# A change to a kernel

A Trainium2 kernel in raw Bass. Each change is traced through the code before it is run; then its result is given, and at the end why.

## The inputs

The reference program's inputs, by name, type and shape:

~~~text
x: float32 [6250, 128]
src: int32 [206250]
dst: int32 [206250]
edge_attr_16: float32 [206250, 16]
edge_attr_16_n2: float32 [206250, 16]
L0_gnn_weight: float32 [128, 128]
L0_gnn_bias: float32 [128]
L1_gnn_Wq: float32 [128, 64]
L1_gnn_Wang_k: float32 [128, 16]
L1_gnn_Wlin_k: float32 [128, 64]
L1_gnn_W1k: float32 [16, 64]
L1_gnn_b1k: float32 [64]
L1_gnn_W2k: float32 [64, 64]
L1_gnn_Wang_v: float32 [128, 16]
L1_gnn_Wlin_v: float32 [128, 128]
L1_gnn_W1v: float32 [16, 64]
L1_gnn_b1v: float32 [64]
L1_gnn_W2v: float32 [64, 128]
L1_gnn_Wdot: float32 [8, 8]
L1_gnn_Wout: float32 [128, 128]
~~~

## The kernel

This version passes the check below. Parts that the changes do not touch are left out, as marked.

~~~python
from contextlib import ExitStack
import numpy as np
import concourse.bass as bass
from concourse import mybir
F32 = mybir.dt.float32
BF16 = mybir.dt.bfloat16
F16 = mybir.dt.float16
I32 = mybir.dt.int32
F8 = mybir.dt.float8e4
FR = mybir.dt.float32r
U8 = mybir.dt.uint8
ALU = mybir.AluOpType
ACT = mybir.ActivationFunctionType
AX = mybir.AxisListType
P = 128
D = 128
DQ = 64
H = 8
EA = 16
HID = 64
GT = 4
GE = GT * P
HOPS = 5
ALPHA = 0.1
EPS = 1e-5
BIG = 2.0 ** 100
ROW = D + 2 * H
# ... lines 28 to 30 left out
WT = 8
# ... lines 32 to 35 left out
    held = eng.value_load(flag[0:1, 0:1], min_val=0, max_val=1)
# ... lines 37 to 39 left out
    held = {}
    def sem(name):
        if name not in held:
            held[name] = ctx.enter_context(nc.semaphore(name))
        return held[name]
# ... lines 45 to 63 left out
def program(nc, a, out):
    N = a["n_nodes"]
    NB = a["x"].shape[0] // P
    NP = NB * P
    TILES = a["src_cols"].shape[1]
    G = TILES // GT
# ... lines 70 to 73 left out
    parts = {kind: nc.dram_tensor(f"parts_{kind}", [2 * EA, G * GE], F32, kind="Internal").ap()
             for kind in ("sh", "ea")}
    x1_table = nc.dram_tensor("x1_table", [NP, D], F32, kind="Internal").ap()
    q_first = nc.dram_tensor("q_first", [G * GE + -(-NP // GE) * GE, DQ], F32, kind="Internal").ap()
    q_table = nc.dram_tensor("q_table", [NP, DQ], F32, kind="Internal").ap()
# ... lines 79 to 83 left out
    sums_table = nc.dram_tensor("sums_table", [G * GE, ROW], F32, kind="Internal").ap()
    next_table = nc.dram_tensor("next_table", [a["tile_dst"].shape[1], ROW], F32, kind="Internal").ap()
# ... lines 86 to 89 left out
    with ExitStack() as whole:
        def keep(name, shape, dt=F32):
            return whole.enter_context(nc.sbuf_tensor(name, shape, dt))
        ident = keep("ident", [P, P])
# ... lines 94 to 96 left out
        has_edges = keep("has_edges", [P, NB])
        x_res = keep("x_res", [P, NB, D])
        q_place = keep("q_place", [P, NB], I32)
        row_first = keep("row_first", [P, NB], I32)
        row_next = keep("row_next", [P, NB], I32)
# ... lines 102 to 105 left out
        spent = []
        find_crowded(nc, a, crowded, spent)
        sem = semaphores(nc, whole)
        build_by_lists(nc, sem, a, T_bytes, crowded, 0, same_row, ident, dinv, first_edge, last_edge, has_edges, NB, NP, G)
        build_adjacency(nc, sem, a, T_full, F32, parts, crowded, 1, q_first, same_row, ident, dinv, first_edge,
                        last_edge, has_edges, NB, NP, G, TRASH)
        locate_edges(nc, a, spent, ident, dinv, first_edge, last_edge, has_edges, by_place, dinv_s, src_s, fpos, q_place,
                     row_first, row_next, neg_table, keep_table, NB, G)
        with nc.sbuf_tensor("feats_hops", [P, NB, D], F32) as feats:
            propagate(nc, sem, a, T_bytes, crowded, 0, parts, q_first, ident, dinv_s, x_res, feats, by_block, NB, halves, G)
            propagate_full(nc, sem, a, as_matrix(T_full), crowded, 1, in_order["feats"], ident, dinv, x_res, feats, by_block, NB, halves)
# ... lines 117 to 126 stand in the diff
        def sb(name, shape, dt=F32):
            return ctx.enter_context(nc.sbuf_tensor("c_" + name, shape, dt))
        dst = sb("dst", [P, TILES], I32)
        later = sb("later", [P, TILES], I32)
# ... lines 131 to 137 left out
        spent.extend(held.num for held in (loaded, compared, joined))
        block = ctx.enter_context(nc.Block())
        @block.sync
        def _(sp):
            sp.dma_start(dst[:], a["dst"].rearrange("o (p t) -> (o p) t", p=P)).then_inc(loaded, 16)
            sp.dma_start(later[:], a["dst_later"].rearrange("o (p t) -> (o p) t", p=P)).then_inc(loaded, 16)
        @block.tensor
        def _(pe):
            pe.wait_ge(compared, 3)
            nc.tensor.matmul(over[:, 0:1], ones[:], most[:], start=True, stop=True).then_inc(joined, 1)
        @block.vector
        def _(dve):
            nc.vector.memset(ones[:], 1.0).then_inc(compared, 1)
            dve.wait_ge(loaded, 32)
            nc.vector.tensor_tensor(same[:], dst[:], later[:], ALU.is_equal).then_inc(compared, 1)
            dve.wait_ge(compared, 2)
            nc.vector.tensor_reduce(most[:], same[:], AX.X, ALU.max).then_inc(compared, 1)
            dve.wait_ge(joined, 1)
            nc.vector.tensor_scalar(crowded[:], over[:, 0:1], 0.5, None, ALU.is_gt).then_inc(compared, 1)
            dve.wait_ge(compared, 4)
def build_by_lists(nc, sem, a, T, flag, value, same_row, ident, dinv, first_edge, last_edge, has_edges, NB, NP, G):
    LO = NP // HI
# ... lines 160 to 162 left out
    BATCH = 32
    NBATCH = P // BATCH
    TILE = 8
    STAGE = 64
# ... lines 167 to 174 left out
    with ExitStack() as ctx:
        def sb(name, shape, kind=F32):
            return ctx.enter_context(nc.sbuf_tensor("lists_" + name, shape, kind))
# ... lines 178 to 199 left out
        rows = [sb(f"rows{s}", [P, 2, GE], I32) for s in range(2)]
# ... lines 201 to 214 left out
        staged = [sb(f"staged{s}", [P, STAGE // 2, LO], U8) for s in range(3)]
        deg = sb("deg", [P, NB])
        root = sb("root", [P, NB])
# ... lines 218 to 221 left out
        rows_ps = [ctx.enter_context(nc.psum_tensor(f"lists_rows_ps{r}", [P, 2, 512], F32)) for r in range(3)]
        turn_ps = [ctx.enter_context(nc.psum_tensor(f"lists_turn_ps{s}", [P, 512], F32)) for s in range(2)]
# ... lines 224 to 245 left out
        stored = [sem(f"stored{s}") for s in range(3)]
        fin = sem("fin")
        rooted = sem("rooted")
        block = ctx.enter_context(nc.Block())
# ... lines 250 to 360 left out
                def chain(ins):
                    done[0] += 1
                    ins.then_inc(dve_prep, 1)
                    dve.wait_ge(dve_prep, done[0])
# ... lines 365 to 476 left out
                def turn(m):
                    s = m % 2
                    pe.wait_ge(coded, m + 1)
                    if m >= 2:
                        pe.wait_ge(decoded, m - 1)
                    nc.tensor.transpose(turn_ps[s][:, 0:P], code[s][:].rearrange("p two e -> p (two e)"),
                                        ident[:]).then_inc(turned, 1)
# ... lines 484 to 521 left out
        def sb(name, shape, kind=F32):
            return ctx.enter_context(nc.sbuf_tensor(tag + name, shape, kind))
# ... lines 524 to 543 left out
        pause = sb("pause", [1, 1])
# ... lines 545 to 550 left out
        total = sb("total", [P, WT])
        whole = sb("whole", [P, WT], I32)
        part = sb("part", [P, WT])
# ... lines 554 to 565 left out
        before = sb("before", [P, NB])
        root = sb("root", [P, NB])
# ... lines 568 to 604 left out
        rooted = sem("rooted")
# ... lines 606 to 609 left out
        block = ctx.enter_context(nc.Block())
# ... lines 611 to 740 left out
                def chain(ins):
                    n_small[0] += 1
                    ins.then_inc(dve_prep, 1)
                    dve.wait_ge(dve_prep, n_small[0])
# ... lines 745 to 884 left out
    quads = [(b, min(4, NB - b)) for b in range(0, NB, 4)]
    NQ = len(quads)
# ... lines 887 to 893 left out
        def sb(name, shape, dt=F32):
            return ctx.enter_context(nc.sbuf_tensor(name, shape, dt))
# ... lines 896 to 907 left out
        x_in = sem("x_in")
# ... lines 909 to 923 left out
        scaled = sem("staged")
        summed = sem("summed")
        rounded = sem("part1")
        u_ready = sem("u_ready")
        block = ctx.enter_context(nc.Block())
# ... lines 929 to 1079 left out
        def _(pool):
            def body():
                nc.gpsimd.memset(zeros_q[:], 0.0).then_inc(zeros_set, 1)
            where(nc, pool, flag, value, body)
# ... lines 1084 to 1182 left out
    quads = [(b, min(4, NB - b)) for b in range(0, NB, 4)]
    NQ = len(quads)
    with ExitStack() as ctx:
        def sb(name, shape, dt=F32):
            return ctx.enter_context(nc.sbuf_tensor("full_" + name, shape, dt))
# ... lines 1188 to 1195 left out
        x_in = sem("x_in")
# ... lines 1197 to 1204 left out
        looped = sem("staged")
# ... lines 1206 to 1208 left out
        kept = sem("put_in_order")
        block = ctx.enter_context(nc.Block())
# ... lines 1211 to 1336 left out
def first_layer(nc, a, whole_sem, spent, NB, ident, x_res, feats, dinv, x1_table, q_out, q_place, q_table, G):
    Q = [(b, min(4, NB - b)) for b in range(0, NB, 4)]
    NQ = len(Q)
    with ExitStack() as ctx:
        def sb(name, shape, dt=F32):
            return ctx.enter_context(nc.sbuf_tensor(f"l0_{name}", shape, dt))
        def pair(name, shape):
            return [sb(f"{name}{s}", shape) for s in range(2)]
        def ps(name):
            return ctx.enter_context(nc.psum_tensor(f"l0_{name}", [P, 512], F32))
        def sem(name):
            held = ctx.enter_context(nc.semaphore(f"l0_{name}"))
            spent.append(held.num)
            return held
        w = sb("w", [D, D])
        eps = sb("eps", [P, 1])
        share = sb("share", [P, NB])
        bias_row = sb("bias_row", [P, D])
        f_t = pair("f_t", [D, 4, P])
        z = pair("z", [P, 4, D])
        stats = pair("stats", [P, 4, 6])
        mv = pair("mv", [P, 4, 2])
        sd = pair("sd", [P, 4])
        rs = pair("rs", [P, 4])
        x_t = pair("x_t", [D, 4, P])
        wq_t = sb("wq_t", [DQ, D])
        wdot = sb("wdot", [DQ, DQ])
        wqd = sb("wqd", [D, DQ])
        q_all = sb("q_all", [P, NB, DQ])
        middle = G // 2 * GE
        mid_dst = sb("mid_dst", [P, 1], I32)
# ... lines 1368 to 1370 left out
        mid_q = sb("mid_q", [P, DQ])
        f_ps = [ps("f_ps0"), ps("f_ps1")]
        y_ps = [ps("y_ps0"), ps("y_ps1")]
        x_ps = [ps("x_ps0"), ps("x_ps1")]
        q_ps = [ps("q_ps0"), ps("q_ps1")]
        w_in, wdot_clear, const, q_ready = sem("w_in"), sem("wdot_clear"), sem("const"), sem("q_ready")
        mid_in, mid_set, mid_stored = sem("mid_in"), sem("mid_set"), sem("mid_stored")
        mid_got = whole_sem("mid_got")
        shared, biased = sem("shared"), sem("biased")
        f_turned, f_copied, multiplied, summed = sem("f_turned"), sem("f_copied"), sem("multiplied"), sem("summed")
        measured, aggregated, rooted, inverted = sem("measured"), sem("aggregated"), sem("rooted"), sem("inverted")
        normalised, stored = sem("normalised"), sem("stored")
        x_turned, x_copied, q_done, q_kept, q_tabled = (sem("x_turned"), sem("x_copied"), sem("q_done"), sem("q_kept"),
                                                        sem("q_tabled"))
        q_scattered = whole_sem("q_scattered")
        block = ctx.enter_context(nc.Block())
# ... lines 1387 to 1429 left out
            def turn(q):
                if q >= 2:
                    pe.wait_ge(f_copied, q - 1)
                for j in range(Q[q][1]):
                    tr = nc.tensor.transpose(f_ps[q % 2][:, j * P:(j + 1) * P], feats[:, Q[q][0] + j, :], ident[:])
                tr.then_inc(f_turned, 1)
            def multiply(q):
                pe.wait_ge(f_copied, q + 1)
                if q >= 2:
                    pe.wait_ge(summed, q - 1)
                for j in range(Q[q][1]):
                    mm = nc.tensor.matmul(y_ps[q % 2][:, j * D:(j + 1) * D], f_t[q % 2][:, j, :], w[:], start=True, stop=True)
                mm.then_inc(multiplied, 1)
            def turn_x(q):
                pe.wait_ge(normalised, q + 1)
                if q >= 2:
                    pe.wait_ge(x_copied, q - 1)
                for j in range(Q[q][1]):
                    tr = nc.tensor.transpose(x_ps[q % 2][:, j * P:(j + 1) * P], x_res[:, Q[q][0] + j, :], ident[:])
                tr.then_inc(x_turned, 1)
# ... lines 1450 to 1473 left out
            def copy_f(q):
                act.wait_ge(f_turned, q + 1)
                if q >= 2:
                    act.wait_ge(multiplied, q - 1)
                nc.scalar.copy(f_t[q % 2][:, 0:Q[q][1], :], cols(f_ps[q % 2], q)).then_inc(f_copied, 1)
            def root(q):
                n = Q[q][1]
                act.wait_ge(aggregated, q + 1)
                nc.scalar.activation(sd[q % 2][:, 0:n], mv[q % 2][:, 0:n, 1], ACT.Sqrt, bias=eps[:, 0:1]).then_inc(rooted, 1)
            def copy_x(q):
                act.wait_ge(x_turned, q + 1)
                if q >= 2:
                    act.wait_ge(q_done, q)
                nc.scalar.copy(x_t[q % 2][:, 0:Q[q][1], :], cols(x_ps[q % 2], q)).then_inc(x_copied, 1)
            def keep_q(q):
                n = Q[q][1]
                act.wait_ge(q_done, q + 2)
                nc.scalar.copy(quad(q_all, q), q_ps[q % 2][:, 0:n * DQ].rearrange("p (j c) -> p j c", c=DQ)).then_inc(q_kept, 1)
# ... lines 1492 to 1505 left out
        def _(dve):
# ... lines 1507 to 1512 left out
            def measure(q):
# ... lines 1514 to 1518 left out
                for j in range(n):
                    last = nc.vector.scalar_tensor_tensor(
# ... lines 1521 to 1524 left out
                for j in range(n):
                    last = nc.vector.bn_stats(stats[s][:, j, :], z[s][:, j, :])
                last.then_inc(measured, 1)
                dve.wait_ge(measured, q + 1)
                for j in range(n):
                    last = nc.vector.bn_aggr(mv[s][:, j, :], stats[s][:, j, :])
                last.then_inc(aggregated, 1)
            def normalise(q):
# ... lines 1533 to 1537 left out
                for j in range(n):
                    last = nc.vector.tensor_scalar(x_res[:, b + j, :], z[s][:, j, :], mv[s][:, j, 0:1], rs[s][:, j:j + 1],
                                                   ALU.subtract, ALU.mult)
                last.then_inc(normalised, 1)
            for q in range(NQ + 1):
                if q < NQ:
                    measure(q)
                if q >= 1:
                    normalise(q - 1)
                if q == 1:
                    dve.wait_ge(mid_in, 16)
                    nc.vector.tensor_scalar(mid_low[:], mid_dst[:], P - 1, None, ALU.bitwise_and).then_inc(mid_set, 1)
                    nc.vector.tensor_scalar(mid_high[:], mid_dst[:], 7, None, ALU.logical_shift_right).then_inc(mid_set, 1)
                    dve.wait_ge(mid_set, 2)
# ... lines 1552 to 1800 stand in the diff
    C = a["chain_dst"].shape[1]
    B = a["tile_dst"].shape[1] // P
    with ExitStack() as ctx:
        def sb(name, shape, dt=F32):
            return ctx.enter_context(nc.sbuf_tensor(f"s_{name}", shape, dt))
# ... lines 1806 to 1822 left out
        turned = [ctx.enter_context(nc.psum_tensor(f"s_turned{c}", [P, 512], F32)) for c in range(4)]
# ... lines 1824 to 1833 left out
        steps = ctx.enter_context(nc.semaphore("s_steps"))
        small = ctx.enter_context(nc.semaphore("s_small"))
        kept = ctx.enter_context(nc.semaphore("s_kept"))
        stored = ctx.enter_context(nc.semaphore("s_stored"))
# ... lines 1838 to 1840 left out
        spent.extend(held.num for held in (tiles_in, chain_in, counted, steps, small, kept, stored, scanned, turn_done, copied, src_in,
                                              place_set, ordered_done, src_set, *out_done, *back_in))
        block = ctx.enter_context(nc.Block())
        quads = [(b, min(4, B - b)) for b in range(0, B, 4)]
# ... lines 1845 to 1863 left out
        def _(pool):
            nc.gpsimd.iota(iota_i[:], [[1, P]], base=0, channel_multiplier=0).then_inc(counted, 1)
# ... lines 1866 to 1877 left out
        def _(act):
            for n, into in enumerate((dinv_s, q_place)):
                act.wait_ge(ordered_done, n + 1)
                nc.scalar.copy(into[:], order_ps[n][:, 0:NB]).then_inc(copied, 1)
            for n, (b0, size) in enumerate(quads):
                act.wait_ge(turn_done, n + 1)
                nc.scalar.copy(fpos[:, b0 * P:(b0 + size) * P], turned[n][:, 0:size * P]).then_inc(copied, 1)
            act.wait_ge(copied, len(quads) + 2)
# ... lines 1886 to 1888 left out
            def chain(ins):
                done[0] += 1
                ins.then_inc(small, 1)
                dve.wait_ge(small, done[0])
# ... lines 1893 to 1943 left out
def edge_attention(nc, a, whole_sem, spent, parts, x1_table, src_ix, q_first, same_row, neg_table, keep_table, sums_table, ident,
                   fpos, G):
    N = G // 2
    BATCH = 4
    before = list(spent)
    spent.clear()
    NBATCH = -(-N // BATCH)
    LAG = 7
# ... lines 1952 to 1954 left out
    with ExitStack() as ctx:
        def sb(name, shape, dt=F32):
            return ctx.enter_context(nc.sbuf_tensor(f"e_{name}", shape, dt))
        def pair(name, shape, dt=F32):
            return [sb(f"{name}{s}", shape, dt) for s in range(2)]
        def sem(name):
            held = ctx.enter_context(nc.semaphore(f"e_{name}"))
            spent.append(held.num)
            return held
# ... lines 1964 to 1975 left out
        by_head = sb("by_head", [P, 2 * H])
# ... lines 1977 to 1984 left out
        x_t = pair("x_t", [P, 2, GE])
# ... lines 1986 to 1997 left out
        weight = sb("weight", [P, 2 * P])
# ... lines 1999 to 2009 left out
        w_in = sem("w_in")
# ... lines 2011 to 2013 left out
        const = sem("const")
# ... lines 2015 to 2021 left out
        stored = sems("stored")
# ... lines 2023 to 2030 left out
        block = ctx.enter_context(nc.Block())
        n_w = 16 * 12
        def group(i, g):
            return g * N + i
        def on(i):
            return 0 <= i < N
# ... lines 2037 to 2345 left out
        def _(dve):
# ... lines 2347 to 2432 left out
            for i in ITERATIONS:
# ... lines 2434 to 2441 left out
                if on(j):
                    finish_values(i, j)
                if chain_at(i) is not None:
                    find_most(chain_at(i))
                if chain_at(i - 1) is not None:
# ... lines 2447 to 2455 stand in the diff
    B = next_table.shape[0] // P
    W = B * P
    PART = HALF * GT
    with ExitStack() as ctx:
        def sb(name, shape, dt=F32):
# ... lines 2461 to 2466 stand in the diff
        start = sb("start", [P, TILES], I32)
        later = sb("later", [P, TILES], I32)
        link = sb("link", [P, TILES + 1])
        apart = sb("apart", [H, TILES + 1])
# ... lines 2471 to 2474 left out
        dens = sb("dens", [H, TILES])
        run_dens = sb("run_dens", [H, W])
        ones = sb("ones", [H, D])
# ... lines 2478 to 2500 stand in the diff
            return t[0:rows_, at:at + PART].rearrange("c (p t) -> c t p", t=GT)
        def by_part(ps, rows_):
            return ps[0:rows_, 0:PART].rearrange("c (t p) -> c t p", t=GT)
        @block.sync
        def _(sp):
            clear_spent(sp, spent)
            sp.dma_start(heads[0:HALF, :, :, :].rearrange("p h k r -> p h (k r)"),
                         sums_table.rearrange("(h p r) c -> p h (r c)", h=2, p=HALF)[:, :, 0:K * ROW]
# ... lines 2509 to 2518 stand in the diff
            nc.gpsimd.memset(sums[:, TILES:W], 0.0).then_inc(const, 1)
            nc.gpsimd.memset(run_dens[:, TILES:W], 0.0).then_inc(const, 1)
            nc.gpsimd.memset(most[:, TILES:W], -BIG).then_inc(const, 1)
            pool.wait_ge(const, 4)
            per = D // H
            nc.gpsimd.affine_select(out=spread[:], in_=ones[:], compare_op=ALU.is_ge, fill=0.0, base=0,
                                    pattern=[[1, D]], channel_multiplier=-per).then_inc(const, 1)
# ... lines 2526 to 2540 stand in the diff
            def turn(ps, n, c0, c1, done):
                g, half = sets[n]
                for t in range(GT):
                    tr = nc.tensor.transpose(ps[0:c1 - c0, t * HALF:(t + 1) * HALF],
                                             heads[0:HALF, half, g * GT + t, c0:c1], ident[0:HALF, 0:HALF])
                tr.then_inc(done, 1)
# ... lines 2547 to 2561 left out
            for c, src in enumerate((most, run_dens)):
                for b in range(B):
                    tr = nc.tensor.transpose(head_ps[c][:, b * H:(b + 1) * H], src[:, b * P:(b + 1) * P],
                                             ident[0:H, 0:H])
                tr.then_inc(back_heads, 1)
            pe.wait_ge(scaled, 4)
            for n, (b0, size) in enumerate(quads):
                for j in range(size):
# ... lines 2570 to 2575 stand in the diff
                act.wait_ge(dens_turned, n + 1)
                nc.scalar.copy(in_order(dens, H, n), by_part(head_ps[n], H)).then_inc(dens_kept, 1)
            for n in range(4):
                act.wait_ge(sums_turned, n + 1)
                nc.scalar.copy(in_order(sums, P, n), by_part(sum_ps[n], P)).then_inc(sums_kept, 1)
            act.wait_ge(steps, 3)
            nc.scalar.activation(top[:], drop[:], ACT.Exp).then_inc(fell, 1)
            for c in range(2):
                act.wait_ge(back_heads, c + 1)
                nc.scalar.copy(next_rows[:, :, D + c * H:D + (c + 1) * H],
                               head_ps[c][:, 0:B * H].rearrange("p (b h) -> p b h", h=H)).then_inc(rows_kept, 1)
            for n, (b0, size) in enumerate(quads):
# ... lines 2588 to 2596 stand in the diff
            nc.vector.tensor_tensor(link[:, 1:TILES + 1], start[:], later[:], ALU.is_equal).then_inc(flags, 1)
            nc.vector.memset(link[:, 0:1], 0.0).then_inc(flags, 1)
            dve.wait_ge(flags, 2)
# ... lines 2600 to 2619 left out
            for n in range(4):
                dve.wait_ge(spread_done, n + 1)
                at = slice(n * PART, (n + 1) * PART)
                nc.vector.tensor_tensor(sums[:, at], sum_ps[n][:, 0:PART], sums[:, at], ALU.mult).then_inc(steps, 1)
# ... lines 2624 to 2655 stand in the diff
    from concourse.bass_utils import run_bass_kernel_spmd as _run
    n_nodes, n_edges = inputs["x"].shape[0], inputs["src"].shape[0]
    np_rows = (n_nodes // P + 1) * P
    padded = -(-n_edges // (2 * WE)) * 2 * WE
    def rows(v, n):
        return np.concatenate([v, np.zeros((n - v.shape[0],) + v.shape[1:], v.dtype)])
    fill = np.full(padded - n_edges, n_nodes, np.int32)
    src = np.concatenate([np.asarray(inputs["src"], np.int32), fill])
    dst = np.concatenate([np.asarray(inputs["dst"], np.int32), fill])
# ... lines 2665 to 2712 left out
~~~

## The check

Each version is built for the chip and then run in the instruction-level simulator with its race detector on. The run must end, and the outputs must be finite and agree with the reference within bounds. A version can fail by a data race, a semaphore race, a deadlock, NaN or inf, wrong values, a read of memory that it has not written, or a refusal by the build. The simulator fills memory that was never written with NaN and refuses most reads of bytes that still belong to an earlier tile. The race detector takes semaphore waits and drains, with what follows from them, as order. Queue order serves between TensorE's matmuls and transposes, except in the row-tile case below; on another engine it does not order a compute instruction's write after an earlier compute instruction's read, whatever the distance. It also counts as data races, when nothing orders them, two engines on one PSUM bank and 32-partition quadrant, reads included; two matmuls from different row tiles of one tiling mode into one bank and quadrant; and two Pool instructions in which different Q7 cores both read or both write the same 16 partitions, the cores being counted from each operand's start partition. A wait on an engine's compute instruction covers its earlier compute instructions. Most reads of SBUF or PSUM bytes last written under another tensor's name are refused, padding included.

## Change 1, to the kernel above

~~~diff
--- before.py
+++ after.py
@@ -117,10 +117,7 @@
             first_layer(nc, a, sem, spent, NB, ident, x_res, feats, dinv_s, x1_table, q_first, q_place, q_table, G)
         edge_attention(nc, a, sem, spent, parts, x1_table, src_s, q_first, same_row, neg_table, keep_table, sums_table, ident,
                        fpos, G)
-        with nc.sbuf_tensor("feats_edges", [P, NB, D], F32) as feats:
-            attention_output(nc, a, sem, spent, sums_table, next_table, x1_table, ident, row_first, row_next, has_edges, x_res, feats,
-                             NB, G)
-            node_layer(nc, sem, spent, "l1", NB, N, ident, x_res, feats, a["Wout"], None, out, None, None, None, None, G)
+        last_layer(nc, a, sem, spent, sums_table, next_table, x1_table, ident, row_first, row_next, has_edges, x_res, out, NB, N, G)
 def find_crowded(nc, a, crowded, spent):
     TILES = a["dst"].shape[1] // P
     with ExitStack() as ctx:
@@ -1552,249 +1549,6 @@
                     nc.vector.scalar_tensor_tensor(out=mid_ix[:], in0=mid_low[:], scalar=float(NB), in1=mid_high[:],
                                                    op0=ALU.mult, op1=ALU.add).then_inc(mid_set, 1)
             dve.wait_ge(normalised, NQ)
-def node_layer(nc, whole_sem, spent, tag, NB, N, ident, x_res, feats, weight, bias, out, a, q_out, q_place, q_table, G):
-    with ExitStack() as ctx:
-        def sb(name, shape, dt=F32):
-            return ctx.enter_context(nc.sbuf_tensor(f"{tag}_{name}", shape, dt))
-        def pair(name, shape):
-            return [sb(f"{name}{s}", shape) for s in range(2)]
-        def ps(name):
-            return ctx.enter_context(nc.psum_tensor(f"{tag}_{name}", [P, 512], F32))
-        def sem(name):
-            held = ctx.enter_context(nc.semaphore(f"{tag}_{name}"))
-            spent.append(held.num)
-            return held
-        with_q = q_out is not None
-        w = sb("w", [D, D])
-        eps = sb("eps", [P, 1])
-        stage = pair("stage", [P, D])
-        f_t = pair("f_t", [D, P])
-        z = pair("z", [P, D])
-        stats = pair("stats", [P, 6])
-        mv = pair("mv", [P, 2])
-        sd = pair("sd", [P, 1])
-        rs = pair("rs", [P, 1])
-        normed = pair("normed", [P, D])
-        pause = sb("pause", [1, 1])
-        tps = [ps("tps0"), ps("tps1")]
-        yps = [ps("yps0"), ps("yps1")]
-        if bias is not None:
-            bias_row = sb("bias_row", [P, D])
-        if with_q:
-            x_t = pair("x_t", [D, P])
-            wq_t = sb("wq_t", [DQ, D])
-            wdot = sb("wdot", [DQ, DQ])
-            wqd = sb("wqd", [D, DQ])
-            q_all = sb("q_all", [P, NB, DQ])
-            middle = G // 2 * GE
-            mid_dst = sb("mid_dst", [P, 1], I32)
-            mid_q = sb("mid_q", [P, DQ])
-            tqs = [ps("tqs0"), ps("tqs1")]
-            qps = [ps("qps0"), ps("qps1")]
-        w_in = sem("w_in")
-        const = sem("const")
-        if bias is not None:
-            biased = sem("biased")
-        staged = sem("staged")
-        f_turned = sem("f_turned")
-        f_copied = sem("f_copied")
-        multiplied = sem("multiplied")
-        summed = sem("summed")
-        steps = sem("steps")
-        aggregated = sem("aggregated")
-        rooted = sem("rooted")
-        inverted = sem("inverted")
-        normalised = sem("normalised")
-        kept = sem("kept")
-        stored = sem("stored")
-        if with_q:
-            x_turned = sem("x_turned")
-            x_copied = sem("x_copied")
-            q_done = sem("q_done")
-            q_kept = sem("q_kept")
-            q_stored = whole_sem("q_scattered")
-            q_tabled = sem("q_tabled")
-            mid_in = sem("mid_in")
-            mid_got = whole_sem("mid_got")
-            mid_stored = sem("mid_stored")
-        block = ctx.enter_context(nc.Block())
-        LAG = 3
-        def over_blocks(eng, step):
-            peeled = LAG + 3
-            pairs = max(0, (NB - peeled) // 2)
-            for i in range(min(peeled, NB + LAG)):
-                step(i, i % 2)
-            if pairs:
-                with eng.Fori(peeled // 2, peeled // 2 + pairs) as k:
-                    step(k * 2, 0)
-                    step(k * 2 + 1, 1)
-            for i in range(peeled + 2 * pairs, NB + LAG):
-                step(i, i % 2)
-        def on(i, lag):
-            return not isinstance(i, int) or 0 <= i - lag < NB
-        def later(b):
-            return not isinstance(b, int) or b >= 2
-        n_w = 16 * (1 + (bias is not None) + (1 + H) * with_q)
-        @block.sync
-        def _(sp):
-            sp.dma_start(w[:], weight).then_inc(w_in, 16)
-            if bias is not None:
-                sp.dma_start(bias_row[:], bias.to_broadcast([P, D])).then_inc(w_in, 16)
-            if with_q:
-                sp.dma_start(wq_t[:], a["wq_t"]).then_inc(w_in, 16)
-                sp.wait_ge(const, 2)
-                for h in range(H):
-                    e = DQ // H
-                    sp.dma_start(wdot[h * e:(h + 1) * e, h * e:(h + 1) * e], a["Wdot"]).then_inc(w_in, 16)
-                sp.dma_start(mid_dst[:], a["dst"][:, middle:middle + 1].to_broadcast([P, 1])).then_inc(mid_in, 16)
-                sp.wait_ge(q_kept, NB)
-                sp.dma_start(q_table.rearrange("(b p) q -> p b q", p=P), q_all[:]).then_inc(q_tabled, 16)
-            sp.wait_ge(kept, NB)
-            whole, rest = divmod(N, P)
-            if with_q:
-                sp.dma_start(out, x_res[:]).then_inc(stored, 16)
-                sp.wait_ge(mid_got, 16)
-                sp.wait_ge(q_stored, 16 * NB)
-                sp.dma_start(q_out[middle:middle + 1, :], mid_q[0:1, :]).then_inc(mid_stored, 16)
-                sp.wait_ge(stored, 16)
-                sp.wait_ge(mid_stored, 16)
-            else:
-                sp.dma_start(out[0:whole * P, :].rearrange("(b p) d -> p b d", p=P),
-                             x_res[:, 0:whole, :]).then_inc(stored, 16)
-                if rest:
-                    sp.dma_start(out[whole * P:N, :], x_res[0:rest, whole, :]).then_inc(stored, 16)
-                sp.wait_ge(stored, 16 + 16 * (rest > 0))
-        @block.gpsimd
-        def _(pool):
-            nc.gpsimd.memset(eps[:], EPS).then_inc(const, 1)
-            if with_q:
-                nc.gpsimd.memset(wdot[:], 0.0).then_inc(const, 1)
-            def step(b, s):
-                if not on(b, 0):
-                    return
-                if later(b):
-                    pool.wait_ge(f_turned, b - 1)
-                nc.gpsimd.tensor_copy(stage[s][:], feats[:, bass.ds(b, 1), :].rearrange("p o d -> p (o d)")
-                                      ).then_inc(staged, 1)
-            over_blocks(pool, step)
-            if with_q:
-                pool.wait_ge(q_kept, NB)
-                for b in range(NB):
-                    nc.gpsimd.indirect_dma_start(
-                        q_out, bass.IndirectOffsetOnAxis(ap=q_place[:, b:b + 1], axis=0),
-                        q_all[:, b, :], None).then_inc(q_stored, 16)
-                pool.wait_ge(mid_in, 16)
-                pool.wait_ge(q_tabled, 16)
-                nc.gpsimd.indirect_dma_start(
-                    mid_q[:], None, q_table,
-                    bass.IndirectOffsetOnAxis(ap=mid_dst[:, 0:1], axis=0)).then_inc(mid_got, 16)
-                pool.wait_ge(q_stored, 16 * NB)
-        @block.tensor
-        def _(pe):
-            pe.wait_ge(w_in, n_w)
-            if with_q:
-                nc.tensor.matmul(qps[1][:, 0:DQ], wq_t[:], wdot[:], start=True, stop=True).then_inc(q_done, 1)
-            extra = 1 if with_q else 0
-            def turn(b, s):
-                pe.wait_ge(staged, b + 1)
-                if later(b):
-                    pe.wait_ge(f_copied, b - 1)
-                nc.tensor.transpose(tps[s][:, 0:P], stage[s][:], ident[:]).then_inc(f_turned, 1)
-            def multiply(b, s):
-                pe.wait_ge(f_copied, b + 1)
-                if later(b):
-                    pe.wait_ge(summed, b - 1)
-                nc.tensor.matmul(yps[s][:, 0:D], f_t[s][:], w[:], start=True, stop=True).then_inc(multiplied, 1)
-            def turn_x(b, s):
-                pe.wait_ge(normalised, b + 1)
-                if later(b):
-                    pe.wait_ge(x_copied, b - 1)
-                nc.tensor.transpose(tqs[s][:, 0:P], normed[s][:], ident[:]).then_inc(x_turned, 1)
-            def queries(b, s):
-                pe.wait_ge(x_copied, b + 1)
-                pe.wait_ge(q_kept, b - 1) if later(b) else pe.wait_ge(const, 3)
-                nc.tensor.matmul(qps[s][:, 0:DQ], x_t[s][:], wqd[:], start=True, stop=True).then_inc(q_done, 1)
-            def step(i, s):
-                if on(i, 0):
-                    turn(i, s)
-                if on(i, 1):
-                    multiply(i - 1, 1 - s)
-                if with_q and on(i, 2):
-                    turn_x(i - 2, s)
-                if with_q and on(i, 3):
-                    queries(i - 3, 1 - s)
-            over_blocks(pe, step)
-        @block.scalar
-        def _(act):
-            act.wait_ge(const, 1)
-            if with_q:
-                act.wait_ge(q_done, 1)
-                nc.scalar.copy(wqd[:], qps[1][:, 0:DQ]).then_inc(const, 1)
-            def copy_f(b, s):
-                act.wait_ge(f_turned, b + 1)
-                if later(b):
-                    act.wait_ge(multiplied, b - 1)
-                nc.scalar.copy(f_t[s][:], tps[s][:, 0:P]).then_inc(f_copied, 1)
-            def root(b, s):
-                act.wait_ge(aggregated, b + 1)
-                nc.scalar.activation(sd[s][:], mv[s][:, 1:2], ACT.Sqrt, bias=eps[:, 0:1]).then_inc(rooted, 1)
-            def copy_x(b, s):
-                act.wait_ge(x_turned, b + 1)
-                if later(b):
-                    act.wait_ge(q_done, b)
-                nc.scalar.copy(x_t[s][:], tqs[s][:, 0:P]).then_inc(x_copied, 1)
-            def keep_q(b, s):
-                act.wait_ge(q_done, b + 2)
-                nc.scalar.copy(q_all[:, bass.ds(b, 1), :].rearrange("p o d -> p (o d)"),
-                               qps[s][:, 0:DQ]).then_inc(q_kept, 1)
-            def step(i, s):
-                if on(i, 0):
-                    copy_f(i, s)
-                if on(i, 1):
-                    root(i - 1, 1 - s)
-                if with_q and on(i, 2):
-                    copy_x(i - 2, s)
-                if with_q and on(i, 3):
-                    keep_q(i - 3, 1 - s)
-            over_blocks(act, step)
-        @block.vector
-        def _(dve):
-            if bias is not None:
-                dve.wait_ge(w_in, 32)
-                dve.wait_ge(w_in, n_w)
-                nc.vector.tensor_tensor(x_res[:], x_res[:],
-                                        bias_row[:].unsqueeze(1).to_broadcast([P, NB, D]),
-                                        ALU.add).then_inc(biased, 1)
-                dve.wait_ge(biased, 1)
-            def of_block(b):
-                return x_res[:, bass.ds(b, 1), :].rearrange("p o d -> p (o d)")
-            def measure(b, s):
-                dve.wait_ge(multiplied, b + 1)
-                if later(b):
-                    dve.wait_ge(kept, b - 1)
-                nc.vector.tensor_tensor(z[s][:], yps[s][:, 0:D], of_block(b), ALU.add).then_inc(summed, 1)
-                dve.wait_ge(summed, b + 1)
-                nc.vector.bn_stats(stats[s][:], z[s][:]).then_inc(steps, 1)
-                dve.wait_ge(steps, b + 1)
-                nc.vector.memset(pause[:], 0.0)
-                nc.vector.bn_aggr(mv[s][:], stats[s][:]).then_inc(aggregated, 1)
-            def normalise(b, s):
-                dve.wait_ge(rooted, b + 1)
-                nc.vector.reciprocal(rs[s][:], sd[s][:]).then_inc(inverted, 1)
-                dve.wait_ge(inverted, b + 1)
-                if with_q and later(b):
-                    dve.wait_ge(x_turned, b - 1)
-                nc.vector.tensor_scalar(normed[s][:], z[s][:], mv[s][:, 0:1], rs[s][:, 0:1],
-                                        ALU.subtract, ALU.mult).then_inc(normalised, 1)
-                nc.vector.tensor_scalar(of_block(b), z[s][:], mv[s][:, 0:1], rs[s][:, 0:1],
-                                        ALU.subtract, ALU.mult).then_inc(kept, 1)
-            def step(i, s):
-                if on(i, 1):
-                    measure(i - 1, 1 - s)
-                if on(i, 2):
-                    normalise(i - 2, s)
-            over_blocks(dve, step)
-            dve.wait_ge(kept, NB)
 def locate_edges(nc, a, spent, ident, dinv, first_edge, last_edge, has_edges, by_place, dinv_s, src_s, fpos, q_place, row_first,
                  row_next, neg_table, keep_table, NB, G):
     N = G // 2
@@ -2447,9 +2201,13 @@
                     add_weights(chain_at(i - 1))
                 if on(i):
                     keys(i)
-def attention_output(nc, a, whole_sem, spent, sums_table, next_table, x1_table, ident, row_first, row_next, has_edges, x_res, feats,
-                     NB, G):
+def last_layer(nc, a, whole_sem, spent, sums_table, next_table, x1_table, ident, row_first, row_next, has_edges, x_res, out,
+               NB, nodes, G):
     N = G // 2
+    Q = [(b, min(4, NB - b)) for b in range(0, NB, 4)]
+    NQ = len(Q)
+    PARTS = [(b, min(8, NB - b)) for b in range(0, NB, 8)]
+    NPARTS = len(PARTS)
     TILES = G * GT
     K = 2 * GT
     HALF = N // 2
@@ -2461,6 +2219,8 @@
             return ctx.enter_context(nc.sbuf_tensor(f"o_{name}", shape, dt))
         def sem(name):
             return ctx.enter_context(nc.semaphore(f"o_{name}"))
+        def pair(name, shape):
+            return [sb(f"{name}{s}", shape) for s in range(2)]
         rows = sb("rows", [P, NB, ROW])
         more = sb("more", [P, NB, ROW])
         heads = sb("heads", [P, 2, K, ROW])
@@ -2478,23 +2238,36 @@
         spread = sb("spread", [H, D])
         next_rows = sb("next_rows", [P, B, ROW])
         peak = sb("peak", [P, NB, H])
-        fall = [sb(f"fall{n}", [P, NB, H]) for n in range(2)]
-        scale = fall
-        part = [peak, sb("part", [P, NB, H])]
-        total, inverse = part
+        fall = sb("fall", [P, 2, NB, H])
+        scale = [fall[:, n, :, :] for n in range(2)]
+        share = [sb(f"share{n}", [P, NB, H]) for n in range(2)]
+        w = sb("w", [D, D])
+        eps = sb("eps", [P, 1])
+        f_t = pair("f_t", [D, 4, P])
+        z = pair("z", [P, 4, D])
+        stats = pair("stats", [P, 4, 6])
+        mv = pair("mv", [P, 4, 2])
+        sd = pair("sd", [P, 4])
+        rs = pair("rs", [P, 4])
         sum_ps = [ctx.enter_context(nc.psum_tensor(f"o_sum_ps{n}", [P, 512], F32)) for n in range(4)]
         head_ps = [ctx.enter_context(nc.psum_tensor(f"o_head_ps{n}", [P, 512], F32)) for n in range(4)]
-        first_got, next_got = whole_sem("first_got"), whole_sem("next_got")
+        first_got, next_got = whole_sem("first_got"), [whole_sem(f"next_got{p}") for p in range(NPARTS)]
         heads_in, start_in, table_out = sem("heads_in"), sem("start_in"), sem("table_out")
         const, flags = sem("const"), sem("flags")
         most_turned, dens_turned, sums_turned = sem("most_turned"), sem("dens_turned"), sem("sums_turned")
         tops_kept, dens_kept, sums_kept = sem("tops_kept"), sem("dens_kept"), sem("sums_kept")
         steps, fell, spread_done, scaled, scanned = sem("steps"), sem("fell"), sem("spread_done"), sem("scaled"), sem("scanned")
         back, back_heads, rows_kept = sem("back"), sem("back_heads"), sem("rows_kept")
-        merged, exped, x_in = sem("merged"), sem("exped"), sem("x_in")
+        fallen, chained, exped, x_in = sem("fallen"), sem("chained"), sem("exped"), sem("x_in")
+        w_in, merged, normalised, stored = sem("w_in"), sem("merged"), sem("normalised"), sem("stored")
+        f_turned, f_copied, multiplied, summed = sem("f_turned"), sem("f_copied"), sem("multiplied"), sem("summed")
+        measured, aggregated, rooted, inverted = sem("measured"), sem("aggregated"), sem("rooted"), sem("inverted")
+        f_ps, y_ps = sum_ps[0:2], sum_ps[2:4]
         block = ctx.enter_context(nc.Block())
         sets = [(g, half) for g in range(2) for half in range(2)]
         quads = [(b, min(4, B - b)) for b in range(0, B, 4)]
+        of_part = [[q for q, (b, n) in enumerate(Q) if p0 <= b < p0 + size] for p0, size in PARTS]
+        part_of = [p for p in range(NPARTS) for q in of_part[p]]
         def in_order(t, rows_, n):
             g, half = sets[n]
             at = (g * N + half * HALF) * GT
@@ -2509,10 +2282,20 @@
                          ).then_inc(heads_in, 16)
             sp.dma_start(start[:], a["tile_start"].to_broadcast([P, TILES])).then_inc(start_in, 16)
             sp.dma_start(later[:], a["tile_later"].to_broadcast([P, TILES])).then_inc(start_in, 16)
+            sp.dma_start(w[:], a["Wout"]).then_inc(w_in, 16)
             sp.dma_start(x_res[:], x1_table.rearrange("(p b) d -> p b d", b=NB)).then_inc(x_in, 16)
             sp.wait_ge(rows_kept, len(quads) + 2)
             sp.dma_start(next_table.rearrange("(b p) r -> p b r", p=P), next_rows[:]).then_inc(table_out, 16)
-            sp.wait_ge(x_in, 16)
+            for q, (b, n) in enumerate(Q):
+                sp.wait_ge(normalised, q + 1)
+                whole = min(n, nodes // P - b)
+                if whole > 0:
+                    sp.dma_start(out[b * P:(b + whole) * P, :].rearrange("(j p) d -> p j d", p=P),
+                                 x_res[:, b:b + whole, :]).then_inc(stored, 16)
+                if whole < n and nodes > (b + whole) * P:
+                    sp.dma_start(out[(b + whole) * P:nodes, :],
+                                 x_res[0:nodes - (b + whole) * P, b + whole, :]).then_inc(stored, 16)
+            sp.wait_ge(stored, 16 * sum((b < nodes // P) + (b <= nodes // P < b + n and nodes % P > 0) for b, n in Q))
         @block.gpsimd
         def _(pool):
             nc.gpsimd.memset(ones[:], 1.0).then_inc(const, 1)
@@ -2526,15 +2309,18 @@
             pool.wait_ge(const, 5)
             nc.gpsimd.affine_select(out=spread[:], in_=spread[:], compare_op=ALU.is_ge, fill=0.0, base=per - 1,
                                     pattern=[[-1, D]], channel_multiplier=per).then_inc(const, 1)
+            nc.gpsimd.memset(eps[:], EPS).then_inc(const, 1)
+            pool.wait_ge(heads_in, 16)
             for b in range(NB):
                 nc.gpsimd.indirect_dma_start(
                     rows[:, b, :], None, sums_table,
                     bass.IndirectOffsetOnAxis(ap=row_first[:, b:b + 1], axis=0)).then_inc(first_got, 16)
             pool.wait_ge(table_out, 16)
-            for b in range(NB):
-                nc.gpsimd.indirect_dma_start(
-                    more[:, b, :], None, next_table,
-                    bass.IndirectOffsetOnAxis(ap=row_next[:, b:b + 1], axis=0)).then_inc(next_got, 16)
+            for p, (b0, size) in enumerate(PARTS):
+                for b in range(b0, b0 + size):
+                    nc.gpsimd.indirect_dma_start(
+                        more[:, b, :], None, next_table,
+                        bass.IndirectOffsetOnAxis(ap=row_next[:, b:b + 1], axis=0)).then_inc(next_got[p], 16)
         @block.tensor
         def _(pe):
             pe.wait_ge(heads_in, 16)
@@ -2570,6 +2356,25 @@
                     tr = nc.tensor.transpose(sum_ps[n][:, j * P:(j + 1) * P], sums[:, (b0 + j) * P:(b0 + j + 1) * P],
                                              ident[:])
                 tr.then_inc(back, 1)
+            pe.wait_ge(w_in, 16)
+            pe.wait_ge(rows_kept, len(quads) + 2)
+            for q in range(NQ + 1):
+                if q < NQ:
+                    b0, n = Q[q]
+                    pe.wait_ge(merged, part_of[q] + 1)
+                    if q >= 2:
+                        pe.wait_ge(f_copied, q - 1)
+                    for j in range(n):
+                        tr = nc.tensor.transpose(f_ps[q % 2][:, j * P:(j + 1) * P], rows[:, b0 + j, 0:D], ident[:])
+                    tr.then_inc(f_turned, 1)
+                if q >= 1:
+                    pe.wait_ge(f_copied, q)
+                    if q >= 3:
+                        pe.wait_ge(summed, q - 2)
+                    for j in range(Q[q - 1][1]):
+                        mm = nc.tensor.matmul(y_ps[(q - 1) % 2][:, j * D:(j + 1) * D], f_t[(q - 1) % 2][:, j, :], w[:],
+                                              start=True, stop=True)
+                    mm.then_inc(multiplied, 1)
         @block.scalar
         def _(act):
             for n in range(4):
@@ -2588,9 +2393,26 @@
                 act.wait_ge(back, n + 1)
                 nc.scalar.copy(next_rows[:, b0:b0 + size, 0:D],
                                sum_ps[n][:, 0:size * P].rearrange("p (b d) -> p b d", d=D)).then_inc(rows_kept, 1)
-            for n in range(2):
-                act.wait_ge(merged, 2 + n)
-                nc.scalar.activation(scale[n][:], fall[n][:], ACT.Exp).then_inc(exped, 1)
+            act.wait_ge(const, 7)
+            for p in range(NPARTS + 1):
+                if p < NPARTS:
+                    b0, size = PARTS[p]
+                    act.wait_ge(fallen, p + 1)
+                    nc.scalar.activation(fall[:, :, b0:b0 + size, :], fall[:, :, b0:b0 + size, :], ACT.Exp).then_inc(exped, 1)
+                if p >= 1:
+                    for q in of_part[p - 1]:
+                        n = Q[q][1]
+                        act.wait_ge(aggregated, q + 1)
+                        nc.scalar.activation(sd[q % 2][:, 0:n], mv[q % 2][:, 0:n, 1], ACT.Sqrt,
+                                             bias=eps[:, 0:1]).then_inc(rooted, 1)
+                if p < NPARTS:
+                    for q in of_part[p]:
+                        n = Q[q][1]
+                        act.wait_ge(f_turned, q + 1)
+                        if q >= 2:
+                            act.wait_ge(multiplied, q - 1)
+                        nc.scalar.copy(f_t[q % 2][:, 0:n, :],
+                                       f_ps[q % 2][:, 0:n * P].rearrange("p (j c) -> p j c", c=P)).then_inc(f_copied, 1)
         @block.vector
         def _(dve):
             dve.wait_ge(start_in, 32)
@@ -2624,32 +2446,77 @@
             dve.wait_ge(steps, 7)
             nc.vector.tensor_tensor_scan(out=sums[:, TILES - 1::-1], data0=link[:, TILES:0:-1], data1=sums[:, TILES - 1::-1],
                                          initial=0.0, op0=ALU.mult, op1=ALU.add).then_inc(scaled, 4)
-            def of_head(v):
-                return v[:].unsqueeze(3).to_broadcast([P, NB, H, D // H])
-            def by_head(v):
-                return v[:, :, 0:D].rearrange("p b (h c) -> p b h c", h=H)
             done = [0]
             def chain(ins):
                 done[0] += 1
-                ins.then_inc(merged, 1)
-                dve.wait_ge(merged, done[0])
+                ins.then_inc(chained, 1)
+                dve.wait_ge(chained, done[0])
+            def find_falls(p):
+                b0, size = PARTS[p]
+                at = slice(b0, b0 + size)
+                dve.wait_ge(next_got[p], 16 * size)
+                chain(nc.vector.tensor_tensor(peak[:, at, :], rows[:, at, D:D + H], more[:, at, D:D + H], ALU.max))
+                nc.vector.tensor_tensor(fall[:, 0, at, :], rows[:, at, D:D + H], peak[:, at, :], ALU.subtract)
+                nc.vector.tensor_tensor(fall[:, 1, at, :], more[:, at, D:D + H], peak[:, at, :], ALU.subtract).then_inc(fallen, 1)
+            def merge(p):
+                b0, size = PARTS[p]
+                at = slice(b0, b0 + size)
+                dve.wait_ge(exped, p + 1)
+                nc.vector.tensor_tensor(share[0][:, at, :], rows[:, at, D + H:ROW], scale[0][:, at, :], ALU.mult)
+                chain(nc.vector.tensor_tensor(share[1][:, at, :], more[:, at, D + H:ROW], scale[1][:, at, :], ALU.mult))
+                chain(nc.vector.tensor_tensor(share[0][:, at, :], share[0][:, at, :], share[1][:, at, :], ALU.add))
+                chain(nc.vector.reciprocal(share[1][:, at, :], share[0][:, at, :]))
+                chain(nc.vector.tensor_tensor(share[1][:, at, :], share[1][:, at, :],
+                                              has_edges[:, at].unsqueeze(2).to_broadcast([P, size, H]), ALU.mult))
+                nc.vector.tensor_tensor(scale[0][:, at, :], scale[0][:, at, :], share[1][:, at, :], ALU.mult)
+                chain(nc.vector.tensor_tensor(scale[1][:, at, :], scale[1][:, at, :], share[1][:, at, :], ALU.mult))
+                for n, src in enumerate((rows, more)):
+                    last = nc.vector.tensor_tensor(
+                        src[:, at, 0:D].rearrange("p b (h c) -> p b h c", h=H),
+                        src[:, at, 0:D].rearrange("p b (h c) -> p b h c", h=H),
+                        scale[n][:, at, :].unsqueeze(3).to_broadcast([P, size, H, D // H]), ALU.mult)
+                chain(last)
+                nc.vector.tensor_tensor(rows[:, at, 0:D], rows[:, at, 0:D], more[:, at, 0:D], ALU.add).then_inc(merged, 1)
+            def measure(q):
+                b, n = Q[q]
+                s = q % 2
+                dve.wait_ge(multiplied, q + 1)
+                if q >= 2:
+                    dve.wait_ge(normalised, q - 1)
+                nc.vector.tensor_tensor(z[s][:, 0:n, :], y_ps[s][:, 0:n * D].rearrange("p (j d) -> p j d", d=D),
+                                        x_res[:, b:b + n, :], ALU.add).then_inc(summed, 1)
+                dve.wait_ge(summed, q + 1)
+                for j in range(n):
+                    last = nc.vector.bn_stats(stats[s][:, j, :], z[s][:, j, :])
+                last.then_inc(measured, 1)
+                dve.wait_ge(measured, q + 1)
+                for j in range(n):
+                    last = nc.vector.bn_aggr(mv[s][:, j, :], stats[s][:, j, :])
+                last.then_inc(aggregated, 1)
+            def normalise(q):
+                b, n = Q[q]
+                s = q % 2
+                dve.wait_ge(rooted, q + 1)
+                nc.vector.reciprocal(rs[s][:, 0:n], sd[s][:, 0:n]).then_inc(inverted, 1)
+                dve.wait_ge(inverted, q + 1)
+                for j in range(n):
+                    last = nc.vector.tensor_scalar(x_res[:, b + j, :], z[s][:, j, :], mv[s][:, j, 0:1], rs[s][:, j:j + 1],
+                                                   ALU.subtract, ALU.mult)
+                last.then_inc(normalised, 1)
             dve.wait_ge(first_got, 16 * NB)
-            dve.wait_ge(next_got, 16 * NB)
-            chain(nc.vector.tensor_tensor(peak[:], rows[:, :, D:D + H], more[:, :, D:D + H], ALU.max))
-            chain(nc.vector.tensor_tensor(fall[0][:], rows[:, :, D:D + H], peak[:], ALU.subtract))
-            chain(nc.vector.tensor_tensor(fall[1][:], more[:, :, D:D + H], peak[:], ALU.subtract))
-            for n, src in enumerate((rows, more)):
-                dve.wait_ge(exped, n + 1)
-                chain(nc.vector.tensor_tensor(part[n][:], src[:, :, D + H:ROW], scale[n][:], ALU.mult))
-            chain(nc.vector.tensor_tensor(total[:], part[0][:], part[1][:], ALU.add))
-            chain(nc.vector.reciprocal(inverse[:], total[:]))
-            chain(nc.vector.tensor_tensor(inverse[:], inverse[:], has_edges[:].unsqueeze(2).to_broadcast([P, NB, H]),
-                                          ALU.mult))
-            for n, src in enumerate((rows, more)):
-                chain(nc.vector.tensor_tensor(scale[n][:], scale[n][:], inverse[:], ALU.mult))
-                chain(nc.vector.tensor_tensor(by_head(src), by_head(src), of_head(scale[n]), ALU.mult))
-            chain(nc.vector.tensor_tensor(feats[:], rows[:, :, 0:D], more[:, :, 0:D], ALU.add))
-_OUT = ((6250, 128), "float32")
+            dve.wait_ge(x_in, 16)
+            for p in range(NPARTS + 1):
+                if p < NPARTS:
+                    find_falls(p)
+                if p >= 1:
+                    for q in of_part[p - 1]:
+                        measure(q)
+                if p < NPARTS:
+                    merge(p)
+                if p >= 1:
+                    for q in of_part[p - 1]:
+                        normalise(q)
+            dve.wait_ge(normalised, NQ)
 def kernel(**inputs):
     import concourse.bacc as _bacc
     from concourse import mybir as _mybir
~~~

### Trace

1. The hunks, in diff order.
 - Call site: the `feats_edges` scope, `attention_output` and `node_layer` are replaced by one `last_layer` call.
 - `node_layer` is removed whole, with its `l1_` buffers, semaphores and four `ps` tiles.
 - The new signature takes `out` and `nodes`. It adds `Q` (quads of blocks) and `PARTS` (eights of blocks).
 - Buffers: `fall` becomes one tensor, `scale` becomes views of it, and `share`, `w`, `eps`, `f_t`, `z`, `stats`, `mv`, `sd`, `rs` are new. `f_ps, y_ps = sum_ps[0:2], sum_ps[2:4]` reuses four banks.
 - Semaphores: `next_got` becomes a list; `fallen`, `chained`, `w_in`, `normalised`, `stored` and the layer counters are added; `merged` gets a new meaning.
 - sync: a load of `w` and stores of `out` per quad.
 - gpsimd: a memset of `eps`, a wait on `heads_in`, gathers per part.
 - tensor: a pipelined transpose and matmul loop over quads.
 - scalar: exp per part, Sqrt and copies per quad.
 - vector: `find_falls`, `merge`, `measure`, `normalise` and their loop. The `_OUT` line goes.

2. Sizes. `np_rows = (n_nodes // P + 1) * P`, and the removed `_OUT` gives 6250 nodes, so there are 6272 rows and NB = 49. `Q` has 13 quads: 0, 4, ..., 44 of size 4, then (48, 1). `PARTS` has 7 entries: six of size 8, then (48, 1). `of_part` is [0,1], [2,3], [4,5], ..., [12]. `part_of` is therefore 0,0,1,1,2,2,...,6, and both comprehensions give 13 quads in order.

3. Space and names. Is SBUF tighter? `feats` alone was 49·128·4 = 25,088 bytes per partition. The additions are `f_t` 4,096, `z` 4,096, `w` 512, `share` 2·1,568 and a few hundred bytes, while `part` and one [P, NB, H] tensor go. The total falls. PSUM keeps 4 + 4 tiles of one bank each, which fills the 8 banks and no more. Whether unprinted code uses `_OUT` cannot be read here.

4. Constants. ACT does `act.wait_ge(const, 7)` before using `eps`. The increments are the `ones` memset, the memsets of `sums`, `run_dens` and `most`, two `affine_select`, and `eps`: 1 + 3 + 2 + 1 = 7. Pool waits at 4 and 5 precede the later increments, so 7 includes `eps`. The new name `w` is written by `sp.dma_start(w[:], a["Wout"]).then_inc(w_in, 16)` and PE waits for 16.

5. Reuse of `sum_ps`. The PE transposes into `f_ps` come after `pe.wait_ge(rows_kept, len(quads) + 2)`. ACT increments `rows_kept` after its copy from each bank, two for `head_ps` and one per quad of B. Those copies follow the `back` transposes, which follow `pe.wait_ge(scaled, 4)`, which follows the DVE multiplications reading the banks. Earlier users of the banks are behind that chain.

6. First part on DVE. `find_falls(0)` waits `next_got[0]` at 16·8 = 128, from eight gathers on that semaphore alone. `peak` is chained before the two subtractions; `fallen` becomes 1 on the second, whose completion covers the first. ACT waits `fallen` ≥ 1, runs exp in place over both halves of `fall`, and `exped` becomes 1. `merge(0)` waits for it. Its two share products are covered by the wait on the second one's `chained`. Then sum, reciprocal, mask, the two scale products and the row products each sit behind a `chain`. The final add over `rows` does `.then_inc(merged, 1)`: one increment per part, and no other instruction increments `merged`, because `chain` now increments `chained`. After `merge(0)`, `merged` = 1.

7. PE, trip q = 0: `pe.wait_ge(merged, part_of[0] + 1)` asks for 1, met. Four transposes go to `f_ps[0]`; `f_turned` = 1. No multiplication at q = 0. Trip q = 1: the wait asks for 1 again, met; `f_turned` = 2. Then `pe.wait_ge(f_copied, 1)` is met once ACT copies quad 0, which ACT does in p = 0 after its exp, and the matmuls of quad 0 raise `multiplied` to 1.

8. PE, trip q = 2: the first line is `pe.wait_ge(merged, part_of[2] + 1)`, with `part_of[2]` = 1, so it asks for `merged` ≥ 2. The matmuls of quad 1, which would raise `multiplied` to 2, stand below it in the same trip under `if q >= 1`. PE cannot pass the wait to issue them, since its instruction stream is in program order.

9. Does DVE reach `merge(1)` without quad 1's product? The DVE loop at p = 1 runs `find_falls(1)`, then `for q in of_part[0]: measure(q)`, then `merge(1)`. `measure(0)` asks `multiplied` ≥ 1, met in step 7. `measure(1)` does `dve.wait_ge(multiplied, q + 1)` with q = 1, so ≥ 2. Only PE trip q = 2 supplies it. `merge(1)`, the sole source of the second `merged`, is below that wait in DVE's stream.

10. Could another engine break the cycle? ACT at p = 1 runs exp once `fallen` = 2, then Sqrt for quad 0 when `aggregated` = 1, then waits for `aggregated` ≥ 2, which comes from `measure(1)`. It touches neither `merged` nor `multiplied`. Sync waits for `normalised` ≥ 1, behind `merge(1)`. Pool only gathers. So PE holds at `merged` ≥ 2 with `merged` = 1, and DVE holds at `multiplied` ≥ 2 with `multiplied` = 1, on every schedule.

11. The rest, briefly. A middle trip, were it reached, repeats the pattern at each part edge: q = 4 asks `merged` ≥ 3 before quad 3's matmuls, which `measure(3)` needs ahead of `merge(2)`. The last: for q = 12, `min(1, 48 - 48)` = 0 whole blocks, and the remainder store covers 6250 − 6144 = 106 rows; the total is 12 + 1 stores, 208, consistent. WAR on `z`: `measure(q)` waits `normalised` ≥ q − 1, which covers quad q − 2. `x_res` is loaded behind `dve.wait_ge(x_in, 16)` before the first read.

12. Weighing. The accesses up to the stall are ordered by the waits traced above, and no illegal operand shows in the printed lines. The removal of `_OUT` is the one unknown for the build. The certain fault is the cycle between PE's early wait for the next part and DVE measuring the previous part's last quad first. It is met on the second part whatever the timing, so the run is forecast not to end.

Verdict before the run: it deadlocks (chance of passing: 3 in 100).

### Result

The version deadlocked.

~~~text
DeadlockException: Deadlock detected!
simulate(): machine quiescent with 18 timeline(s) still parked — deadlock:
  core 0 I-60232: parked on SemWait { wait: SyncWait { sync_type: semaphore, id: 190, ant_name: Some("o_normalised"), wait_mode: sem_ge_imm, wait_value: Some(1), wait_reg: None }, receive_overhead_ns: 0 }
  core 0 I-60690: parked on SemWait { wait: SyncWait { sync_type: semaphore, id: 191, ant_name: Some("o_merged"), wait_mode: sem_ge_imm, wait_value: Some(2), wait_reg: None }, receive_overhead_ns: 12 }
  core 0 I-60864: parked on SemWait { wait: SyncWait { sync_type: semaphore, id: 159, ant_name: Some("o_aggregated"), wait_mode: sem_ge_imm, wait_value: Some(2), wait_reg: None }, receive_overhead_ns: 8 }
  core 0 I-61010: parked on SemWait { wait: SyncWait { sync_type: semaphore, id: 186, ant_name: Some("o_multiplied"), wait_mode: sem_ge_imm, wait_value: Some(2), wait_reg: None }, receive_overhead_ns: 7 }
[cut]
~~~

## Trying a fix

Steps 8 to 10 found it: PE is parked on `o_merged` 2, DVE on `o_multiplied` 2, ACT on `o_aggregated` 2, sync on `o_normalised` 1; the list is cut. Quad `q - 1`'s matmuls must precede PE's `merged` wait; moving them keeps DVE's order.

~~~diff
--- before.py
+++ after.py
@@ -2360,4 +2360,12 @@
             pe.wait_ge(rows_kept, len(quads) + 2)
             for q in range(NQ + 1):
+                if q >= 1:
+                    pe.wait_ge(f_copied, q)
+                    if q >= 3:
+                        pe.wait_ge(summed, q - 2)
+                    for j in range(Q[q - 1][1]):
+                        mm = nc.tensor.matmul(y_ps[(q - 1) % 2][:, j * D:(j + 1) * D], f_t[(q - 1) % 2][:, j, :], w[:],
+                                              start=True, stop=True)
+                    mm.then_inc(multiplied, 1)
                 if q < NQ:
                     b0, n = Q[q]
@@ -2368,12 +2376,4 @@
                         tr = nc.tensor.transpose(f_ps[q % 2][:, j * P:(j + 1) * P], rows[:, b0 + j, 0:D], ident[:])
                     tr.then_inc(f_turned, 1)
-                if q >= 1:
-                    pe.wait_ge(f_copied, q)
-                    if q >= 3:
-                        pe.wait_ge(summed, q - 2)
-                    for j in range(Q[q - 1][1]):
-                        mm = nc.tensor.matmul(y_ps[(q - 1) % 2][:, j * D:(j + 1) * D], f_t[(q - 1) % 2][:, j, :], w[:],
-                                              start=True, stop=True)
-                    mm.then_inc(multiplied, 1)
         @block.scalar
         def _(act):
~~~

Trip 2 now raises `multiplied` to 2 before it asks for `merged` 2, so `measure(1)` and `merge(1)` can follow; every later part edge works alike. The moved matmuls need only `f_copied` and `summed` counts from earlier quads, and no count or space total changes. The remaining risk is a fault that the stall hid, such as a stale semaphore or a race in later quads; the printed waits cover the buffer reuse. Chance of passing: 84 in 100.

The patched version passed the check.

The run confirms that the patch ends the deadlock; it was not run on a chip. It adds more order than needed: inside a part, quad `q`'s transposes now stand below `pe.wait_ge(f_copied, q)`, so they can no longer overlap ScalarE's copy of quad `q - 1`. That wait makes `pe.wait_ge(f_copied, q - 1)` redundant. No second fault showed.

## Why change 1 failed

The rule comes from the code: a wait holds back everything below it in its engine's stream, so two streams that each wait for what stands below the other's wait never move.

Before the change, no such pair was possible here. `attention_output` finished the whole merge before `node_layer` began, and the tensor engine's loop there had no wait on `merged`.

A chip would hang too (not run): the Trainium skill's page on debugging hangs names unsatisfiable semaphore waits as a usual cause, and no timing can satisfy these.

The trace in hindsight. The forecast before the run was right. Steps 8 and 9 decided it, and step 10 predicted the other two printed waits.

Step 3 is false in "`part` and one [P, NB, H] tensor go": only `part[1]` goes. The old code held `peak`, two `fall` tensors and one `part`, four in all; the new one holds five such sizes. The total still falls, since `feats` was 25,088 bytes.

Step 5 says "Those copies follow the `back` transposes", which is false of the two `head_ps` copies: they follow `back_heads`, above `pe.wait_ge(scaled, 4)`. The tensor engine passes that wait itself before the reuse, so the conclusion stands.

Step 10 is too wide in saying that ScalarE "touches neither `merged` nor `multiplied`": its copies have `act.wait_ge(multiplied, q - 1)` from quad 2 on. It increments neither, so the cycle holds.

Recounted and right: 13 quads, 7 parts, `const` 7, 16·8 = 128, 106 rows, 208 for `stored`. The doubt about `_OUT` is settled: the failing version built and ran to the deadlock, and the patched version passed. The patched version keeps the waits that steps 5 and 11 relied on.

To carry over. When a loop is software-pipelined across engines, check at each group boundary that an engine's early wait for the next group does not stand above work the other engine needs before it produces that group.
